# A change to a kernel

A Trainium2 kernel in raw Bass. Each change is traced through the code before it is run; then its result is given, and at the end why.

## The inputs

The reference program's inputs, by name, type and shape:

~~~text
x: float32 [4096, 256]
adj: int32 [4096, 4096]
L0_gnn_W_self: float32 [256, 256]
L0_gnn_b_self: float32 [256]
L0_gnn_W_nb: float32 [256, 256]
L0_gnn_b_nb: float32 [256]
L0_gnn_W_comb: float32 [512, 256]
L0_gnn_b_comb: float32 [256]
L0_ffn_Wg: float32 [256, 8]
L0_ffn_bg: float32 [8]
L0_ffn_W1: float32 [8, 256, 256]
L0_ffn_b1: float32 [8, 256]
L0_ffn_W2: float32 [8, 256, 256]
L0_ffn_b2: float32 [8, 256]
~~~

## The kernel

This version passes the check below. Parts that the changes do not touch are left out, as marked.

~~~python
from contextlib import ExitStack
import concourse.bass as bass
from concourse import mybir
ALU = mybir.AluOpType
ACT = mybir.ActivationFunctionType
AX = mybir.AxisListType
F32 = mybir.dt.float32
F16 = mybir.dt.float16
F8 = mybir.dt.float8e4
I32 = mybir.dt.int32
U32 = mybir.dt.uint32
RED = bass.bass_isa.ReduceOp
P = 128
Q = 32
G = P // Q
EPS = 1e-5
XS = 2.0 ** 11
def gnn_moe_kernel(nc, x, adj, W_self, b_self, W_nb, b_nb, W_comb, b_comb, Wg, bg, W1, b1, W2, b2, out):
    N, D = x.shape
    E, _, H = W1.shape
    NT = N // P
    B = 4
    NG = NT // B
    KT = D // P
    NQ = N // G
    TT = 2 * P
    CAP = N + TT
    ET = -(-((2 * N + E * (TT - 1)) // TT) // B) * B
    DUM = ET - 2 * N // TT
    RW = 2 * D + 2
    assert D == H == 2 * P and N % (G * P) == 0 and E == 8 and B == 4
    xs_dram = nc.dram_tensor("dispatched", (E * CAP + DUM * TT, RW), F16, kind="Internal").ap()
    yp_dram = nc.dram_tensor("pair_out", (2 * N + (E + DUM) * TT, D), F32, kind="Internal").ap()
    x_v = x.rearrange("(g k c e) d -> g k c (e d)", g=G, k=NG, c=Q, e=B)
    out_v = out.rearrange("(g k c e) d -> g k c (e d)", g=G, k=NG, c=Q, e=B)
    adj_v = adj.rearrange("(b k r e) (g j) -> k e g r b j", b=G, k=NG, r=Q, e=B, g=G)
    yp_v = yp_dram[0:2 * N, :].rearrange("(g k c e) d -> g k c (e d)", g=G, k=NG, c=Q, e=2 * B)
    with ExitStack() as ctx:
        def sb(name, shape, dt):
            return ctx.enter_context(nc.sbuf_tensor(name, shape, dt))
        def sem(name):
            return ctx.enter_context(nc.semaphore(name))
        bank = [ctx.enter_context(nc.psum_tensor(f"bank{i}", [P, 512], F32)) for i in range(8)]
        acc = bank[0:2]
        zbank = bank[0:2] + bank[4:6]
        tps = bank[2:4]
        fold = bank[4:6]
        wps = bank[6:8]
        cbank = bank[7]
        lbank, rbank, tbank = bank[4:6], bank[7], bank[6]
        x_sb = sb("x_sb", [P, NT, D], F32)
        rows = sb("rows", [P, NT * RW], F16)
        row16 = rows[:, :].rearrange("p (t d) -> p t d", t=NT)
        self_sb = rows[:, :].bitcast(F32).rearrange("p (t d) -> p t d", t=NT)
        z_flat = sb("z_flat", [P, NT * (D + 1)], F16)
        z_hi = z_flat[:, :].rearrange("p (t d) -> p t d", t=NT)
        z_lo = sb("z_lo", [P, NT, D], F16)
        stage = sb("stage", [P, 4, 2, NQ], I32)
        mask = sb("mask", [P, 2, G, NQ], F8)
        maskT = sb("maskT", [P, 4, G * NQ], F8)
# ... lines 61 to 94 left out
        both = sb("both", [P, B, E], F16)
# ... lines 96 to 119 left out
        shs = sb("shs", [P, E], F32)
        sc2 = sb("sc2", [P, E], F32)
        cntt = sb("cntt", [P, E], F32)
        nti = sb("nti", [P, E], F32)
        cinc = sb("cinc", [P, E], F32)
        coef = sb("coef", [P, E], F32)
        onesE = sb("onesE", [P, E], F32)
        texp = sb("texp", [P, ET], F32)
        tjmp = sb("tjmp", [P, ET], F32)
        padf = sb("padf", [P, E], F32)
        tab = sb("tab", [P, 2, ET], I32)
        padrow = sb("padrow", [P, E], I32)
        pad = sb("pad", [P, 2, 2 * D], F16)
        padn = sb("padn", [P, E + DUM, 2], I32)
        mask16 = mask[:, :, :, :].rearrange("p a b c -> p (a b c)").bitcast(F16)
        wf = mask16[:, 0:4 * KT * D].rearrange("p (q t n) -> p q t n", q=2, t=KT)
        hl = mask16[:, 4 * KT * D:4 * KT * D + 8 * D].rearrange("p (a n) -> p a n", a=4)
        b2_bc = z_flat[:, :].bitcast(F32)[:, 0:E * H].rearrange("p (e n) -> p e n", e=E)
        ring = stage[:, :, :, :].rearrange("p a b c -> p (a b c)").bitcast(F32)
        cuts = [0]
        def cut(n):
            cuts[0] += n
            assert cuts[0] <= 8 * NQ
            return ring[:, cuts[0] - n:cuts[0]]
        wraw = cut(4 * KT * D).rearrange("p (w t n) -> p w t n", w=4, t=KT)
# ... lines 145 to 148 left out
        R = 4
        erow = cut(R * RW).bitcast(F16).rearrange("p (a s n) -> p a s n", a=R, s=2)
        ehid = cut(2 * TT * KT).rearrange("p (a t n) -> p a t n", a=2, t=KT)
        ehl = cut(2 * TT * KT).bitcast(F16).rearrange("p (a q t n) -> p a q t n", a=2, q=2, t=KT)
        exT = cut(2 * TT * KT).bitcast(F16).rearrange("p (a q n) -> p a (q n)", a=2, q=4)
# ... lines 154 to 158 left out
        ysb = self_sb[:, 0:2 * R, 0:D].rearrange("p (a s) n -> p a s n", s=2)
# ... lines 160 to 177 left out
        s_dg, s_ts, s_x1, s_s2, s_ve2, s_rs2, s_rx2 = (sem(n) for n in (
            "degree_chain", "acc_read", "x1_made", "stats2_chain", "variance2", "rstd2", "scale2"))
        s_xh2, s_hi2, s_lo2, s_tp2, s_xT2, s_lgp = (sem(n) for n in (
            "normalised2", "hi2", "lo2", "transposed2", "transposed2_copied", "logits_product"))
        s_lg = sem("logits")
        s_rc, s_both, s_sl, s_rkp, s_slot = (sem(n) for n in ("route_chain", "one_hots", "slot_chain", "ranks", "slots"))
        s_id, s_sc = sem("pair_numbers"), [sem("first_dispatched"), sem("second_dispatched")]
        s_ew, s_emx, s_emr, s_ech, s_es, s_et, s_eh, s_el = (sem(n) for n in (
            "expert_weights_loaded", "expert_max", "expert_max_all", "expert_chain", "expert_scales", "expert_scaled",
            "expert_hi", "expert_lo"))
        s_tot, s_tch, s_tab, s_padw, s_dum = (sem(n) for n in (
            "totals", "table_chain", "tables", "pads_written", "dummies_written"))
        s_wd, s_wx, s_wc, s_wm = sem("logit_gap"), sem("gap_exp"), sem("mix_chain"), sem("mix_weights")
        s_er = [sem(f"expert_rows_loaded{i}") for i in range(R)]
        s_etp, s_exT, s_ehp, s_eg, s_ehi, s_elo, s_eyp, s_ey = (sem(n) for n in (
            "e_transposed", "e_transposed_copied", "e_hidden_product", "e_hidden", "e_hidden_hi", "e_hidden_lo",
            "e_out_product", "e_out"))
        s_ysc = [sem(f"outputs_scattered{i}") for i in range(R)]
        s_yl, s_o1, s_o2, s_out = [sem("pairs_loaded0"), sem("pairs_loaded1")], sem("first_added"), sem("second_added"), sem("out_written")
        class Chain:
            def __init__(self, eng, s, base):
                self.eng, self.s, self.base, self.n = eng, s, base, 0
            def __call__(self, ins):
                self.n += 1
                ins.then_inc(self.s, 1)
                self.eng.wait_ge(self.s, self.base + self.n)
        def flat(a, t):
            return a[:, at(t), :].rearrange("p o n -> p (o n)")
        def spread(a, n=B):
            return a[:, :].rearrange("p (o e) -> p o e", o=1).to_broadcast((P, n, E))
        def at(t, n=1):
            return slice(t, t + n) if isinstance(t, int) else bass.ds(t, n)
        def div(t, u, known, lag, n):
            return (known - lag) // n if known is not None else (B // n) * kreg[0] + (u - lag) // n
        kreg = [None]
        X1, NORM, LOGIT, SCORE, HOT, SLOT = 3, 4, 6, 9, 12, 15
        EMAX, ESCALE, ESPLIT = 4, 5, 6
        GATE_STEPS = NT + SLOT - B + 1
        def steps(eng, step, peel, end, total=None, tail=0):
            total = NT if total is None else total
            for t in range(B * peel):
                step(t, t, t)
            with eng.Fori(peel, total // B - tail) as k:
                kreg[0] = k
                for e in range(B):
                    step(B * k + e, e, None)
            for t in range(total - B * tail, end):
                step(t, t, t)
        def live(known, lag, total=None):
            total = NT if total is None else total
            return known is None or 0 <= known - lag < total
        def write_pads(eng, to, n, s):
            to = to.rearrange("(p s) n -> p s n", s=2)
            eng.dma_start(to[:, :, 0:2 * D], pad[:, :, :]).then_inc(s, 16)
            eng.dma_start(to[:, :, 2 * D:RW].bitcast(I32).rearrange("p s o -> p (s o)"), padn[:, n, :],
                          allow_slow_non_contiguous=True).then_inc(s, 16)
        def apart(eng):
            eng.nop(nofuse=True)
        block = ctx.enter_context(nc.Block())
        @block.sync
        def _(sp):
            def load_x(k, s):
                for g in range(G):
                    sp.dma_start(x_sb[Q * g:Q * g + Q, B * k:B * k + B, :].rearrange("p e d -> p (e d)"),
                                 x_v[g, k]).then_inc(s, 16)
            load_x(0, s_x[0])
            for w, m in enumerate((W_self, W_nb)):
                sp.dma_start(wraw[:, w], m.rearrange("(t p) n -> p t n", p=P)).then_inc(s_w, 16)
            sp.dma_start(wraw[:, 2:4].rearrange("p w t n -> p (w t) n"),
                         W_comb.rearrange("(t p) n -> p t n", p=P)).then_inc(s_w, 16)
            for k in range(1, NG):
                load_x(k, s_x[min(k, 3)])
            def load_adj(t, u, known):
                for h in range(2):
                    s = 2 * (u % 2) + h
                    if known is None or known >= 2:
                        sp.wait_ge((s_mD, s_mA)[h], t - 1)
                    for g in range(G):
                        if known is not None:
                            src = adj_v[t // B, t % B, g]
                        else:
                            src = adj_v[bass.ds(kreg[0], 1), u, g].rearrange("o r b j -> (o r) b j")
                        sp.dma_start(stage[Q * g:Q * g + Q, s], src[:, 2 * h:2 * h + 2, :]).then_inc(s_adj[s], 16)
            sp.wait_ge(s_cp, 1)
            sp.wait_ge(s_wf, 2)
            steps(sp, load_adj, 1, NT)
            sp.wait_ge(s_pad, 2)
            sp.wait_ge(s_tab, 2)
            for e in range(E):
                row = sp.value_load(padrow[0:1, e:e + 1], min_val=0, max_val=E * CAP - TT)
                write_pads(sp, xs_dram[bass.ds(row, TT), :], e, s_padw)
            sp.wait_ge(s_padw, 32 * E)
            sp.wait_ge(s_dum, 32 * DUM)
            for c in range(2):
                sp.wait_ge(s_sc[c], 16 * NT)
            def load_rows(t, u, known):
                a = u % R
                if known is None or known >= R:
                    sp.wait_ge(s_ysc[a], 32 * div(t, u, known, 0, R))
                row = sp.value_load(tab[0:1, 0, at(t)], min_val=0, max_val=E * CAP + (DUM - 1) * TT)
                sp.dma_start(erow[:, a], xs_dram[bass.ds(row, TT), :].rearrange("(p s) n -> p s n", s=2)).then_inc(s_er[a], 16)
            steps(sp, load_rows, 1, ET, ET)
            for a in range(R):
                sp.wait_ge(s_ysc[a], 32 * (ET // R))
            def load_pairs(k, par, first):
                if not first:
                    sp.wait_ge(s_o2, B * (k - 1))
                    apart(sp)
                for g in range(G):
                    src = yp_v[g, k] if first else yp_v[g, at(k)].rearrange("o c n -> (o c) n")
                    sp.dma_start(yin[Q * g:Q * g + Q, par].rearrange("p e k n -> p (e k n)"), src).then_inc(s_yl[par], 16)
            for k in range(2):
                load_pairs(k, k, True)
            with sp.Fori(1, NG // 2) as kk:
                for par in range(2):
                    load_pairs(2 * kk + par, par, False)
            sp.wait_ge(s_out, 16 * G * NG)
        @block.gpsimd
        def _(pool):
            gp = nc.gpsimd
            pool.dma_start(bcol[:, 0, :], b_self.rearrange("(t p) -> p t", p=P), allow_slow_non_contiguous=True).then_inc(s_small, 16)
            pool.dma_start(bcol[:, 1, :], b_nb.rearrange("(t p) -> p t", p=P), allow_slow_non_contiguous=True).then_inc(s_small, 16)
            pool.dma_start(bc_bc[:, :], b_comb.rearrange("(o n) -> o n", o=1).to_broadcast((P, D))).then_inc(s_small, 16)
            pool.dma_start(bg_bc[:, :], bg.rearrange("(o n) -> o n", o=1).to_broadcast((P, E))).then_inc(s_small, 16)
            pool.dma_start(wg_f[:, :, :], Wg.rearrange("(t p) n -> p t n", p=P)).then_inc(s_small, 16)
            gp.iota(diff[:, :], [[1, P]], base=0, channel_multiplier=-1).then_inc(s_io, 1)
            gp.memset(mhalf[:, :], -0.5).then_inc(s_io, 1)
            small = dict(channel_multiplier=0, allow_small_or_imprecise_dtypes=True)
            gp.iota(iota8[:, :], [[1, E]], base=0, **small).then_inc(s_io, 1)
            gp.iota(region[:, :], [[CAP, E]], base=0, **small).then_inc(s_io, 1)
            for g in range(G):
                pool.wait_ge(s_io, 4 + g)
                gp.iota(pid[Q * g:Q * g + Q, :, :], [[2 * P, NG], [2, B], [1, 2]], base=2 * NQ * g,
                        channel_multiplier=2 * B).then_inc(s_io, 1)
            pool.wait_ge(s_io, 8)
            gp.memset(pad[:, :, :], 0.0).then_inc(s_pad, 1)
            gp.iota(padn[:, :, :], [[TT, E + DUM], [1, 2]], base=2 * N, channel_multiplier=2).then_inc(s_pad, 1)
            def rstd(k):
                pool.wait_ge(s_ve, k + 1)
                gp.tensor_tensor(rs[:, 0, B * k:B * k + B], ve[:, 0, B * k:B * k + B], mhalf[:, :], ALU.pow).then_inc(s_rs, 1)
            rstd(0)
            pool.wait_ge(s_fmx, 2)
            gp.partition_all_reduce(fmr[:, :], fmx[:, :], P, RED.absmax).then_inc(s_fmr, 1)
            for k in range(1, NG):
                rstd(k)
            for e in range(E):
                pool.dma_start(b1c[:, e, :], b1[e].rearrange("(t p) -> p t", p=P), allow_slow_non_contiguous=True).then_inc(s_b12, 16)
            pool.wait_ge(s_pad, 2)
            for q in range(DUM):
                write_pads(pool, xs_dram[E * CAP + q * TT:E * CAP + (q + 1) * TT, :], E + q, s_dum)
            def expert_load(k):
                if k:
                    pool.wait_ge(s_el, 2 * k)
                for w, m in enumerate((W1, W2)):
                    pool.dma_start(wst[:, w], m[k].rearrange("(t p) n -> p t n", p=P)).then_inc(s_ew, 16)
            def expert_max(k):
                pool.wait_ge(s_emx, k + 1)
                gp.partition_all_reduce(emr[:, :], emx[:, :], P, RED.absmax).then_inc(s_emr, 1)
            def expert_scale(k):
                pool.wait_ge(s_es, k + 1)
                for w in range(2):
                    gp.tensor_scalar(wst[:, w], wst[:, w], s12[:, w:w + 1], None, ALU.mult).then_inc(s_et, 1)
            def expert_split(k):
                pool.wait_ge(s_et, 2 * k + 2)
                for w in range(2):
                    gp.tensor_copy(w12[:, k, w, 0], wst[:, w]).then_inc(s_eh, 1)
                pool.wait_ge(s_eh, 2 * k + 2)
                for w in range(2):
                    gp.tensor_tensor(w12[:, k, w, 1], wst[:, w], w12[:, k, w, 0], ALU.subtract).then_inc(s_el, 1)
            def numbers(k, c):
                gp.tensor_copy(self_sb[:, B * k:B * k + B, D:D + 1].bitcast(I32), pid[:, B * k:B * k + B, c:c + 1]).then_inc(s_id, 1)
            def dispatch(k, c):
                if c == 0:
                    pool.wait_ge(s_lo2, B * k + B)
                    pool.wait_ge(s_hi2, B * k + B)
                    pool.wait_ge(s_slot, k + 1)
                else:
                    pool.wait_ge(s_sc[0], 16 * B * (k + 1))
                numbers(k, c)
                pool.wait_ge(s_id, 2 * k + c + 1)
                for t in range(B * k, B * k + B):
                    gp.indirect_dma_start(
                        out=xs_dram[:, :], out_offset=bass.IndirectOffsetOnAxis(ap=slot[:, t, c:c + 1], axis=0),
                        in_=self_sb[:, t, :].bitcast(F16), in_offset=None).then_inc(s_sc[c], 16)
            expert_load(0)
            for s in range(GATE_STEPS + 1):
                if 0 <= s - X1 < NT:
                    t = s - X1
                    pool.wait_ge(s_ve2, t + 1)
                    gp.tensor_tensor(rs[:, 1, t:t + 1], ve[:, 1, t:t + 1], mhalf[:, 0:1], ALU.pow).then_inc(s_rs2, 1)
                for lag, part in ((EMAX, expert_max), (ESCALE, expert_scale), (ESPLIT, expert_split)):
                    if 0 <= s - lag < NT and (s - lag) % B == 0:
                        part((s - lag) // B)
                        if part is expert_split and s - lag + B < NT:
                            expert_load((s - lag) // B + 1)
                if s == NT + X1:
                    pool.wait_ge(s_mm, NT)
                    gp.iota(q256[:, :, :], [[0, E], [TT, N // TT]], base=0, **small).then_inc(s_iot, 1)
                    gp.iota(tio[:, :, :], [[1, ET], [0, E]], base=0, **small).then_inc(s_iot, 1)
                    pool.dma_start(b2_bc[:, :, :].rearrange("p e n -> p (e n)"),
                                   b2.rearrange("(o e) n -> o (e n)", o=1).to_broadcast((P, E * H))).then_inc(s_b2, 16)
                if s >= SLOT and s % B == SLOT % B:
                    dispatch((s - SLOT) // B, 0)
                if s > SLOT and s % B == (SLOT + 1) % B:
                    dispatch((s - SLOT) // B, 1)
            def scatter(t, u, known):
                pool.wait_ge(s_ey, t + 1)
                apart(pool)
                for s in range(2):
                    gp.indirect_dma_start(
                        out=yp_dram[:, :], out_offset=bass.IndirectOffsetOnAxis(
                            ap=erow[:, u % R, s, 2 * D:RW].bitcast(I32), axis=0),
                        in_=ysb[:, u % R, s, :], in_offset=None).then_inc(s_ysc[u % R], 16)
            steps(pool, scatter, 0, ET, ET)
        @block.scalar
        def _(act):
            sc = nc.scalar
            def setup_step(t, u, known):
                if live(known, 0):
                    if known is None or known >= 2:
                        act.wait_ge(s_lo, t - 1)
                    act.wait_ge(s_nb, div(t, u, known, 0, B) + 1)
                    sc.activation(xh[:, u % 2, :], flat(x_sb, t), ACT.Identity, bias=nbx[:, at(t)],
                                  scale=rs[:, 0, at(t)]).then_inc(s_xh, 1)
                    if known is None or known >= 4:
                        act.wait_ge(s_tp, t - 3)
                    act.wait_ge(s_xh, t + 1)
                    sc.copy(hl[:, u % 4, 0:D], xh[:, u % 2, :]).then_inc(s_hi, 1)
                if live(known, 2):
                    act.wait_ge(s_tp, t - 1)
                    if known is None or known >= 6:
                        act.wait_ge(s_zp, t - 5)
                    sc.copy(xT[:, (u - 2) % 4, :], tp16[(u - 2) % 2]).then_inc(s_xT, 1)
                if live(known, 4):
                    act.wait_ge(s_zp, t - 3)
                    sc.mul(z_hi[:, at(t - 4), 0:D].rearrange("p o d -> p (o d)"), zbank[(u - 4) % 4][:, D:2 * D],
                           2.0 ** -19).then_inc(s_zhi, 1)
            steps(act, setup_step, 2, NT + 4)
            def main_step(t, u, known):
                if live(known, 0):
                    s = 2 * (u % 2) + 1
                    act.wait_ge(s_adj[s], 64 * (div(t, u, known, 0, 2) + 1))
                    if known is None or known >= 2:
                        act.wait_ge(s_T, t - 1)
                    apart(act)
                    sc.activation(mask[:, u % 2, 2:4, :], stage[:, s], ACT.Sigmoid, bias=m100[:, 0:1], scale=200.0,
                                  saturate=False).then_inc(s_mA, 1)
                if live(known, NORM):
                    act.wait_ge(s_xh2, t - NORM + 1)
                    sc.copy(row16[:, at(t - NORM), 0:D].rearrange("p o d -> p (o d)"), xh[:, (u - NORM) % 2, :]).then_inc(s_hi2, 1)
                if live(known, LOGIT):
                    act.wait_ge(s_tp2, t - LOGIT + 1)
                    if known is None or known - LOGIT >= 4:
                        act.wait_ge(s_lgp, t - LOGIT - 3)
                    sc.copy(xT[:, (u - LOGIT) % 4, :], tps[(u - LOGIT) % 2][:, :]).then_inc(s_xT2, 1)
            act.wait_ge(s_cst, 1)
            act.wait_ge(s_zp, NT)
            steps(act, main_step, 3, NT + LOGIT)
            act.wait_ge(s_wd, 1)
            sc.activation(wexp[:, :], wdif[:, :], ACT.Exp).then_inc(s_wx, 1)
            def expert_step(t, u, known):
                ex = act.value_load(tab[0:1, 1, at(t)], min_val=0, max_val=E - 1)
                act.wait_ge(s_ehp, t + 1)
                if known is None or known >= 2:
                    act.wait_ge(s_elo, t - 1)
                for h in range(KT):
                    sc.activation(ehid[:, u % 2, h, :], acc[u % 2][:, TT * h:TT * h + TT], ACT.Gelu,
                                  bias=b1c[:, bass.ds(ex, 1), h], scale=sc1[:, bass.ds(ex, 1)]).then_inc(s_eg, 1)
                act.wait_ge(s_eg, 2 * t + 2)
                if known is None or known >= 2:
                    act.wait_ge(s_eyp, t - 1)
                sc.activation(ehl[:, u % 2, 0].rearrange("p t n -> p (t n)"), ehid[:, u % 2].rearrange("p t n -> p (t n)"),
                              ACT.Copy, scale=shs[:, bass.ds(ex, 1)]).then_inc(s_ehi, 1)
            act.wait_ge(s_tab, 2)
            act.wait_ge(s_b12, 16 * E)
            steps(act, expert_step, 1, ET, ET)
            with act.Fori(0, NG) as k:
                act.wait_ge(s_o2, B * k + B)
                for g in range(G):
                    act.dma_start(out_v[g, bass.ds(k, 1)].rearrange("o c n -> (o c) n"),
                                  x_sb[Q * g:Q * g + Q, bass.ds(B * k, B), :].rearrange("p e d -> p (e d)")).then_inc(s_out, 16)
        @block.vector
        def _(dve):
            v = nc.vector
            def stats_a(k):
                for e in range(B):
                    v.bn_stats(st6[:, 0, e, :], flat(x_sb, B * k + e)).then_inc(s_st, 1)
                dve.wait_ge(s_st, 2 * B * k + B)
                for e in range(B):
                    if e == 0:
                        apart(dve)
                    v.bn_aggr(mv[:, e, :], st6[:, 0, e, :]).then_inc(s_st, 1)
                dve.wait_ge(s_st, 2 * B * (k + 1))
                v.tensor_scalar(ve[:, 0, at(B * k, B)], mv[:, :, 1],
                                EPS, XS ** -2, ALU.add, ALU.mult).then_inc(s_ve, 1)
            def stats_b(k):
                dve.wait_ge(s_rs, k + 1)
                v.scalar_tensor_tensor(nbx[:, at(B * k, B)], mv[:, :, 0],
                                       -1.0, rs[:, 0, at(B * k, B)], ALU.mult, ALU.mult).then_inc(s_nb, 1)
            def powers(ch, out_, inv, mx):
                ch(v.tensor_scalar(mx, mx, 1e-30, None, ALU.max))
                ch(v.tensor_scalar(out_.bitcast(U32), mx.bitcast(U32), 0x7F800000, None, ALU.bitwise_and))
                ch(v.reciprocal(inv, out_))
# ... lines 481 to 503 left out
            dve.wait_ge(s_wsum, KT)
            v.tensor_reduce(fmx[:, 0:1], wsum[:, :, :].rearrange("p t n -> p (t n)"), AX.X, ALU.max, apply_absolute_value=True).then_inc(s_fmx, 1)
            v.tensor_reduce(fmx[:, 1:2], wg_f[:, :, :].rearrange("p t n -> p (t n)"), AX.X, ALU.max, apply_absolute_value=True).then_inc(s_fmx, 1)
            dve.wait_ge(s_cp, 1)
            v.tensor_tensor(const_bc[:, :], cbank[:, 0:D], bc_bc[:, :], ALU.add).then_inc(s_cb, 1)
# ... lines 509 to 541 left out
            def main_step(t, u, known):
# ... lines 543 to 549 left out
                if live(known, X1):
                    j, p, r = t - X1, acc[(u - X1) % 2], (u - X1) % 4
                    dve.wait_ge(s_mm, j + 1)
                    v.tensor_scalar(sdeg[:, r:r + 1], p[:, D:D + 1], 1.0, scw[:, 4:5], ALU.max, ALU.mult).then_inc(s_dg, 1)
                if live(known, 0):
                    s = 2 * (u % 2)
                    dve.wait_ge(s_adj[s], 64 * (div(t, u, known, 0, 2) + 1))
                    apart(dve)
                    v.tensor_scalar(mask[:, u % 2, 0:2, :], stage[:, s], 0.0, None, ALU.is_gt, saturate=False).then_inc(s_mD, 1)
# ... lines 559 to 569 left out
                if live(known, X1):
                    dve.wait_ge(s_ts, j + 1)
                    v.scalar_tensor_tensor(flat(x_sb, j), tsum[:, r % 2, :], 0.0, flat(x_sb, j), ALU.max, ALU.add).then_inc(s_x1, 1)
                if live(known, 0):
                    dve.wait_ge(s_mD, t + 1)
# ... lines 575 to 600 left out
            def expert_max(k):
                dve.wait_ge(s_ew, 32 * (k + 1))
                dve.wait_ge(s_b12, 16 * E)
                for w in range(2):
                    v.tensor_reduce(emx[:, w:w + 1], wst[:, w].rearrange("p t n -> p (t n)"), AX.X, ALU.max, apply_absolute_value=True)
                v.tensor_reduce(emx[:, 2:3], flat(b1c, k), AX.X, ALU.max, apply_absolute_value=True).then_inc(s_emx, 1)
            def expert_scales(k):
                dve.wait_ge(s_emr, k + 1)
                ch = Chain(dve, s_ech, 4 * k)
                v.tensor_copy(ecl[:, 0:2], emr[:, 0:2])
                ch(v.scalar_tensor_tensor(ecl[:, 2:3], emr[:, 0:1], float(D), emr[:, 2:3], ALU.mult, ALU.add))
                powers(ch, ep2[:, :], ein[:, :], ecl[:, :])
                v.tensor_scalar(sc1[:, at(k)], ep2[:, 0:1], 2.0 ** -14 / XS, None, ALU.mult)
                v.tensor_scalar(shs[:, at(k)], ein[:, 2:3], 2.0 ** 14, None, ALU.mult)
                v.scalar_tensor_tensor(sc2[:, at(k)], ep2[:, 2:3], 2.0 ** -28, ep2[:, 1:2], ALU.mult, ALU.mult)
                v.tensor_scalar(s12[:, :], ein[:, 0:2], 2.0 ** 14, None, ALU.mult).then_inc(s_es, 1)
# ... lines 617 to 639 left out
            HN = 6 + B - 1
            def slots(k):
                dve.wait_ge(s_rkp, k + 1)
                ch = Chain(dve, s_sl, 3 * k)
                ch(v.tensor_tensor(rk[:, :, :], rbank[:, 0:B * E].rearrange("p (b e) -> p b e", b=B), spread(region), ALU.add))
                for c in range(2):
                    last = v.tensor_tensor(pick[:, c], hot[:, c], rk[:, :, :], ALU.mult)
                ch(last)
                ch(v.tensor_reduce(slotf[:, :, :], pick[:, :, :, :], AX.X, ALU.add))
                v.tensor_copy(slot[:, at(B * k, B), :].rearrange("p t c -> p c t"), slotf[:, :, :]).then_inc(s_slot, 1)
# ... lines 650 to 657 left out
            ch(v.tensor_scalar(coef[:, :], nti[:, :], -float(TT), float(CAP), ALU.mult, ALU.add))
            ch(v.tensor_tensor(tge[:, :, :], tio[:, :, :], spread(cinc, ET), ALU.is_ge))
            ch(v.tensor_tensor(tgc[:, :, :], tge[:, :, :], spread(coef, ET), ALU.mult))
            ch(v.tensor_reduce(tjmp[:, :], tgc[:, :, :], AX.X, ALU.add))
            ch(v.tensor_reduce(texp[:, :], tge[:, :, :], AX.X, ALU.add))
            v.scalar_tensor_tensor(tab[:, 0, :], tio[:, :, 0], float(TT), tjmp[:, :], ALU.mult, ALU.add)
            v.tensor_scalar(tab[:, 1, :], texp[:, :], float(E - 1), None, ALU.min).then_inc(s_tab, 1)
            v.tensor_tensor(padrow[:, :], cntt[:, :], region[:, :], ALU.add).then_inc(s_tab, 1)
            v.tensor_tensor(wdif[:, :], m12[:, :, 1], m12[:, :, 0], ALU.subtract).then_inc(s_wd, 1)
            dve.wait_ge(s_wx, 1)
            ch(v.tensor_scalar(wden[:, :], wexp[:, :], 1.0, None, ALU.add))
            ch(v.reciprocal(wts[:, 0, :], wden[:, :]))
            v.tensor_tensor(wts[:, 1, :], wexp[:, :], wts[:, 0, :], ALU.mult).then_inc(s_wm, 1)
            def expert_step(t, u, known):
                if live(known, 0, ET):
                    dve.wait_ge(s_etp, t + 1)
                    if known is None or known >= 2:
                        dve.wait_ge(s_ehp, t - 1)
                    v.tensor_copy(exT[:, u % 2, :], etp16[u % 2]).then_inc(s_exT, 1)
                if live(known, 3, ET):
                    j, a = t - 3, (u - 3) % R
                    ex = dve.value_load(tab[0:1, 1, at(j)], min_val=0, max_val=E - 1)
                    dve.wait_ge(s_eyp, j + 1)
                    if known is None or known - 3 >= R:
                        dve.wait_ge(s_ysc[a], 32 * div(t, u, known, 3, R))
                    v.scalar_tensor_tensor(ysb[:, a, :, :], fold[(u - 3) % 2][:, :].rearrange("p (s n) -> p s n", s=2),
                                           sc2[:, bass.ds(ex, 1)], b2_bc[:, bass.ds(ex, 1), :].to_broadcast((P, 2, H)),
                                           ALU.mult, ALU.add).then_inc(s_ey, 1)
                if live(known, 1, ET):
                    j, r = t - 1, (u - 1) % 2
                    ex = dve.value_load(tab[0:1, 1, at(j)], min_val=0, max_val=E - 1)
                    dve.wait_ge(s_ehi, j + 1)
                    v.scalar_tensor_tensor(ehl[:, r, 1].rearrange("p t n -> p (t n)"), ehid[:, r].rearrange("p t n -> p (t n)"),
                                           shs[:, bass.ds(ex, 1)], ehl[:, r, 0].rearrange("p t n -> p (t n)"),
                                           ALU.mult, ALU.subtract).then_inc(s_elo, 1)
            dve.wait_ge(s_b2, 16)
            steps(dve, expert_step, 2, ET + 3, ET)
            def combine(k, kk, par):
                dve.wait_ge(s_yl[par], 16 * G * (kk + 1))
                for e in range(B):
                    t = B * k + e
                    v.scalar_tensor_tensor(flat(x_sb, t), yin[:, par, e, 0, :], wts[:, 0, at(t)], flat(x_sb, t), ALU.mult, ALU.add).then_inc(s_o1, 1)
                for e in range(B):
                    t = B * k + e
                    dve.wait_ge(s_o1, B * (k + 1))
                    v.scalar_tensor_tensor(flat(x_sb, t), yin[:, par, e, 1, :], wts[:, 1, at(t)], flat(x_sb, t), ALU.mult, ALU.add).then_inc(s_o2, 1)
# ... lines 704 to 708 left out
        def _(pe):
            mm = nc.tensor.matmul
            PARTS = ((0, 0), (1, 0), (0, 1))
            pe.wait_ge(s_idt, 1)
            pe.wait_ge(s_w, 48)
            for w in range(2):
                for kt in range(KT):
                    for dt in range(KT):
                        last = nc.tensor.transpose(wps[w][:, kt * D + dt * P:kt * D + dt * P + P],
                                                   wraw[:, w, dt, kt * P:kt * P + P], identf[:, :])
                last.then_inc(s_wtp, 1)
            pe.wait_ge(s_wtc, 2)
            for dt in range(KT):
                for w in range(2):
                    for kt in range(KT):
                        last = mm(fold[dt][:, w * D:w * D + D], wT[:, w, kt, dt * P:dt * P + P], wraw[:, 2 + w, kt, :],
                                  start=(kt == 0), stop=(kt == KT - 1))
            last.then_inc(s_fold, 1)
            pe.wait_ge(s_bb, 2 * KT)
            for w in range(2):
                for kt in range(KT):
                    last = mm(cbank[:, 0:D], bbig[:, w, kt, :], wraw[:, 2 + w, kt, :],
                              start=(w + kt == 0), stop=(w + kt == KT))
            last.then_inc(s_cp, 1)
            def setup_step(t, u, known):
                if live(known, 1):
# ... lines 735 to 738 left out
                    for q in range(2 * KT):
                        last = nc.tensor.transpose(b_[:, q * P:q * P + P], hl[:, (u - 1) % 4, q * P:q * P + P], ident[:, :])
                    last.then_inc(s_tp, 1)
                if live(known, 3):
                    pe.wait_ge(s_xT, t - 2)
# ... lines 744 to 746 left out
                    for xp, wp in PARTS:
                        for kt in range(KT):
                            last = mm(zbank[(u - 3) % 4][:, :], xT[:, (u - 3) % 4, (xp * KT + kt) * P:(xp * KT + kt + 1) * P],
                                      wf[:, wp, kt, :], start=(n == 0), stop=(n == 3 * KT - 1))
                            n += 1
                    last.then_inc(s_zp, 1)
            pe.wait_ge(s_idt, 2)
            pe.wait_ge(s_wf, 2)
            pe.wait_ge(s_wsum, KT)
            steps(pe, setup_step, 2, NT + 3)
            def neighbours(u, half):
                n = NT // 2
                for i in range(n * half, n * half + n):
                    a = maskT8[u % 4][:, i // B, :, i % B]
                    mm(acc[u % 2][:, 0:D + 1], a, z_hi[:, i, :], start=(i == 0), stop=False)
                    last = mm(acc[u % 2][:, 0:D], a, z_lo[:, i, :], start=False, stop=(i == NT - 1))
                return last
            def main_step(t, u, known):
# ... lines 765 to 770 left out
                if live(known, NORM):
# ... lines 772 to 775 left out
                    for q in range(2 * KT):
                        last = mm(tps[(u - NORM) % 2][:, q * P:q * P + P],
                                  row16[:, at(j), q * P:q * P + P].rearrange("p o d -> p (o d)"), ident[:, :],
                                  start=True, stop=True)
                    last.then_inc(s_tp2, 1)
                if live(known, 0):
                    neighbours(u, 1).then_inc(s_mm, 1)
                if live(known, LOGIT):
# ... lines 784 to 788 left out
                    for xp, wp in PARTS:
                        for kt in range(KT):
                            last = mm(lbank[(u - LOGIT) % 2][:, 0:E], xT[:, (u - LOGIT) % 4, (xp * KT + kt) * P:(xp * KT + kt + 1) * P],
                                      wg_s[:, wp, kt, :], start=(n == 0), stop=(n == 3 * KT - 1))
                            n += 1
                    last.then_inc(s_lgp, 1)
                if u % B == HOT % B and live(known, HOT):
                    k = div(t, u, known, HOT, B)
                    pe.wait_ge(s_both, k + 1)
                    mm(rbank[:, 0:B * E], upper[:, :], both[:, :, :].rearrange("p b e -> p (b e)"), start=True, stop=False)
                    mm(rbank[:, 0:B * E], ones[:, :], base[:, 0:B, :].rearrange("p b e -> p (b e)"), start=False, stop=True).then_inc(s_rkp, 1)
            pe.wait_ge(s_self, NT)
            pe.wait_ge(s_zlo, NT)
            pe.wait_ge(s_xT, NT)
            pe.wait_ge(s_cst, 4)
            pe.wait_ge(s_wf, 4)
            pe.wait_ge(s_cb, 1)
            steps(pe, main_step, 3, NT + HOT - B + 1)
            mm(tbank[:, 0:E], ones[:, :], base[:, B, :], start=True, stop=True).then_inc(s_tot, 1)
            def expert_step(t, u, known):
                if live(known, 0, ET):
                    a = u % R
                    pe.wait_ge(s_er[a], 16 * (div(t, u, known, 0, R) + 1))
                    if known is None or known >= 2:
                        pe.wait_ge(s_exT, t - 1)
                    for q in range(2 * KT):
                        for s in range(2):
                            last = nc.tensor.transpose(etp16[u % 2][:, q * TT + s * P:q * TT + s * P + P],
                                                       erow[:, a, s, q * P:q * P + P], ident[:, :])
                    last.then_inc(s_etp, 1)
                if live(known, 1, ET):
                    j, r = t - 1, (u - 1) % 2
                    ex = pe.value_load(tab[0:1, 1, at(j)], min_val=0, max_val=E - 1)
                    pe.wait_ge(s_exT, j + 1)
                    if known is None or known - 1 >= 2:
                        pe.wait_ge(s_eg, 2 * j - 2)
                    for h in range(KT):
                        n = 0
                        for xp, wp in PARTS:
                            for kt in range(KT):
                                w = w12[:, bass.ds(ex, 1), 0, wp, kt, h * P:h * P + P].rearrange("p o n -> p (o n)")
                                last = mm(acc[r][:, h * TT:h * TT + TT], w, exT[:, r, (xp * KT + kt) * TT:(xp * KT + kt + 1) * TT],
                                          start=(n == 0), stop=(n == 3 * KT - 1))
                                n += 1
                    last.then_inc(s_ehp, 1)
                if live(known, 2, ET):
                    j, r = t - 2, (u - 2) % 2
                    ex = pe.value_load(tab[0:1, 1, at(j)], min_val=0, max_val=E - 1)
                    pe.wait_ge(s_elo, j + 1)
                    if known is None or known - 2 >= 2:
                        pe.wait_ge(s_ey, j - 1)
                    for s in range(2):
                        n = 0
                        for xp, wp in PARTS:
                            for kt in range(KT):
                                w = w12[:, bass.ds(ex, 1), 1, wp, kt, :].rearrange("p o n -> p (o n)")
                                last = mm(fold[r][:, s * H:s * H + H], ehl[:, r, xp, kt, s * P:s * P + P], w,
                                          start=(n == 0), stop=(n == 3 * KT - 1))
                                n += 1
                    last.then_inc(s_eyp, 1)
            pe.wait_ge(s_tab, 2)
            pe.wait_ge(s_el, 2 * E)
            steps(pe, expert_step, 1, ET + 2, ET)
_INS = ['x', 'adj', 'L0_gnn_W_self', 'L0_gnn_b_self', 'L0_gnn_W_nb', 'L0_gnn_b_nb', 'L0_gnn_W_comb', 'L0_gnn_b_comb',
        'L0_ffn_Wg', 'L0_ffn_bg', 'L0_ffn_W1', 'L0_ffn_b1', 'L0_ffn_W2', 'L0_ffn_b2']
def kernel(**inputs):
# ... lines 855 to 860 left out
    for name in _INS:
        a = _np.ascontiguousarray(inputs[name])
        arrays[f"in_{name}_dram"] = a
        args.append(nc.dram_tensor(f"in_{name}_dram", a.shape, _mybir.dt.from_np(a.dtype), kind="ExternalInput").ap())
    args.append(nc.dram_tensor("out_0_dram", inputs['x'].shape, _mybir.dt.float32, kind="ExternalOutput").ap())
# ... lines 866 to 869 left out
~~~

## The check

Each version is built for the chip and then run in the instruction-level simulator with its race detector on. The run must end, and the outputs must be finite and agree with the reference within bounds. A version can fail by a data race, a semaphore race, a deadlock, NaN or inf, wrong values, a read of memory that it has not written, or a refusal by the build. The simulator fills memory that was never written with NaN and refuses most reads of bytes that still belong to an earlier tile.

## Change 1, to the kernel above

~~~diff
--- before.py
+++ after.py
@@ -129,6 +129,7 @@
         padf = sb("padf", [P, E], F32)
         tab = sb("tab", [P, 2, ET], I32)
         padrow = sb("padrow", [P, E], I32)
+        enum = sb("enum", [P, 4, 2], I32)
         pad = sb("pad", [P, 2, 2 * D], F16)
         padn = sb("padn", [P, E + DUM, 2], I32)
         mask16 = mask[:, :, :, :].rearrange("p a b c -> p (a b c)").bitcast(F16)
@@ -189,8 +190,8 @@
             "totals", "table_chain", "tables", "pads_written", "dummies_written"))
         s_wd, s_wx, s_wc, s_wm = sem("logit_gap"), sem("gap_exp"), sem("mix_chain"), sem("mix_weights")
         s_er = [sem(f"expert_rows_loaded{i}") for i in range(R)]
-        s_etp, s_exT, s_ehp, s_eg, s_ehi, s_elo, s_eyp, s_ey = (sem(n) for n in (
-            "e_transposed", "e_transposed_copied", "e_hidden_product", "e_hidden", "e_hidden_hi", "e_hidden_lo",
+        s_etp, s_idc, s_exT, s_ehp, s_eg, s_ehi, s_elo, s_eyp, s_ey = (sem(n) for n in (
+            "e_transposed", "e_numbers_copied", "e_transposed_copied", "e_hidden_product", "e_hidden", "e_hidden_hi", "e_hidden_lo",
             "e_out_product", "e_out"))
         s_ysc = [sem(f"outputs_scattered{i}") for i in range(R)]
         s_yl, s_o1, s_o2, s_out = [sem("pairs_loaded0"), sem("pairs_loaded1")], sem("first_added"), sem("second_added"), sem("out_written")
@@ -231,6 +232,16 @@
             eng.dma_start(to[:, :, 0:2 * D], pad[:, :, :]).then_inc(s, 16)
             eng.dma_start(to[:, :, 2 * D:RW].bitcast(I32).rearrange("p s o -> p (s o)"), padn[:, n, :],
                           allow_slow_non_contiguous=True).then_inc(s, 16)
+        def load_experts(eng, held, lags, t, u, known):
+            kept = {j: r for j, r in held.get("tiles", {}).items() if u > 0}
+            held["tiles"] = {}
+            for lag in lags:
+                if live(known, lag, ET):
+                    held[lag] = kept.get(u - lag)
+                    if held[lag] is None:
+                        held[lag] = eng.value_load(tab[0:1, 1, at(t - lag)], min_val=0, max_val=E - 1)
+                    kept[u - lag] = held[lag]
+            held["tiles"] = {j: r for j, r in kept.items() if j > u - max(lags)}
         def apart(eng):
             eng.nop(nofuse=True)
         block = ctx.enter_context(nc.Block())
@@ -273,7 +284,9 @@
             def load_rows(t, u, known):
                 a = u % R
                 if known is None or known >= R:
-                    sp.wait_ge(s_ysc[a], 32 * div(t, u, known, 0, R))
+                    sp.wait_ge(s_etp, t - R + 1)
+                    sp.wait_ge(s_idc, t - R + 1)
+                    apart(sp)
                 row = sp.value_load(tab[0:1, 0, at(t)], min_val=0, max_val=E * CAP + (DUM - 1) * TT)
                 sp.dma_start(erow[:, a], xs_dram[bass.ds(row, TT), :].rearrange("(p s) n -> p s n", s=2)).then_inc(s_er[a], 16)
             steps(sp, load_rows, 1, ET, ET)
@@ -381,14 +394,23 @@
                 if s > SLOT and s % B == (SLOT + 1) % B:
                     dispatch((s - SLOT) // B, 1)
             def scatter(t, u, known):
-                pool.wait_ge(s_ey, t + 1)
-                apart(pool)
-                for s in range(2):
-                    gp.indirect_dma_start(
-                        out=yp_dram[:, :], out_offset=bass.IndirectOffsetOnAxis(
-                            ap=erow[:, u % R, s, 2 * D:RW].bitcast(I32), axis=0),
-                        in_=ysb[:, u % R, s, :], in_offset=None).then_inc(s_ysc[u % R], 16)
-            steps(pool, scatter, 0, ET, ET)
+                if live(known, 3, ET):
+                    a = (u - 3) % R
+                    pool.wait_ge(s_idc, t - 2)
+                    pool.wait_ge(s_ey, t - 2)
+                    apart(pool)
+                    for s in range(2):
+                        gp.indirect_dma_start(
+                            out=yp_dram[:, :], out_offset=bass.IndirectOffsetOnAxis(ap=enum[:, a, s:s + 1], axis=0),
+                            in_=ysb[:, a, s, :], in_offset=None).then_inc(s_ysc[a], 16)
+                if live(known, 0, ET):
+                    a = u % R
+                    if known is None or known >= R:
+                        pool.wait_ge(s_ysc[a], 32 * div(t, u, known, 0, R))
+                    pool.wait_ge(s_er[a], 16 * (div(t, u, known, 0, R) + 1))
+                    apart(pool)
+                    gp.tensor_copy(enum[:, a, :], erow[:, a, :, 2 * D:RW].bitcast(I32).rearrange("p s o -> p (s o)")).then_inc(s_idc, 1)
+            steps(pool, scatter, 1, ET + 3, ET)
         @block.scalar
         def _(act):
             sc = nc.scalar
@@ -437,10 +459,10 @@
             sc.activation(wexp[:, :], wdif[:, :], ACT.Exp).then_inc(s_wx, 1)
             def expert_step(t, u, known):
                 ex = act.value_load(tab[0:1, 1, at(t)], min_val=0, max_val=E - 1)
-                act.wait_ge(s_ehp, t + 1)
                 if known is None or known >= 2:
                     act.wait_ge(s_elo, t - 1)
                 for h in range(KT):
+                    act.wait_ge(s_ehp, 2 * t + h + 1)
                     sc.activation(ehid[:, u % 2, h, :], acc[u % 2][:, TT * h:TT * h + TT], ACT.Gelu,
                                   bias=b1c[:, bass.ds(ex, 1), h], scale=sc1[:, bass.ds(ex, 1)]).then_inc(s_eg, 1)
                 act.wait_ge(s_eg, 2 * t + 2)
@@ -668,15 +690,16 @@
             ch(v.tensor_scalar(wden[:, :], wexp[:, :], 1.0, None, ALU.add))
             ch(v.reciprocal(wts[:, 0, :], wden[:, :]))
             v.tensor_tensor(wts[:, 1, :], wexp[:, :], wts[:, 0, :], ALU.mult).then_inc(s_wm, 1)
+            expert_of = {}
             def expert_step(t, u, known):
+                load_experts(dve, expert_of, (1, 3), t, u, known)
                 if live(known, 0, ET):
                     dve.wait_ge(s_etp, t + 1)
                     if known is None or known >= 2:
-                        dve.wait_ge(s_ehp, t - 1)
+                        dve.wait_ge(s_ehp, 2 * t - 2)
                     v.tensor_copy(exT[:, u % 2, :], etp16[u % 2]).then_inc(s_exT, 1)
                 if live(known, 3, ET):
-                    j, a = t - 3, (u - 3) % R
-                    ex = dve.value_load(tab[0:1, 1, at(j)], min_val=0, max_val=E - 1)
+                    j, a, ex = t - 3, (u - 3) % R, expert_of[3]
                     dve.wait_ge(s_eyp, j + 1)
                     if known is None or known - 3 >= R:
                         dve.wait_ge(s_ysc[a], 32 * div(t, u, known, 3, R))
@@ -684,8 +707,7 @@
                                            sc2[:, bass.ds(ex, 1)], b2_bc[:, bass.ds(ex, 1), :].to_broadcast((P, 2, H)),
                                            ALU.mult, ALU.add).then_inc(s_ey, 1)
                 if live(known, 1, ET):
-                    j, r = t - 1, (u - 1) % 2
-                    ex = dve.value_load(tab[0:1, 1, at(j)], min_val=0, max_val=E - 1)
+                    j, r, ex = t - 1, (u - 1) % 2, expert_of[1]
                     dve.wait_ge(s_ehi, j + 1)
                     v.scalar_tensor_tensor(ehl[:, r, 1].rearrange("p t n -> p (t n)"), ehid[:, r].rearrange("p t n -> p (t n)"),
                                            shs[:, bass.ds(ex, 1)], ehl[:, r, 0].rearrange("p t n -> p (t n)"),
@@ -805,7 +827,9 @@
             pe.wait_ge(s_cb, 1)
             steps(pe, main_step, 3, NT + HOT - B + 1)
             mm(tbank[:, 0:E], ones[:, :], base[:, B, :], start=True, stop=True).then_inc(s_tot, 1)
+            expert_of = {}
             def expert_step(t, u, known):
+                load_experts(pe, expert_of, (1, 2), t, u, known)
                 if live(known, 0, ET):
                     a = u % R
                     pe.wait_ge(s_er[a], 16 * (div(t, u, known, 0, R) + 1))
@@ -818,10 +842,10 @@
                     last.then_inc(s_etp, 1)
                 if live(known, 1, ET):
                     j, r = t - 1, (u - 1) % 2
-                    ex = pe.value_load(tab[0:1, 1, at(j)], min_val=0, max_val=E - 1)
                     pe.wait_ge(s_exT, j + 1)
                     if known is None or known - 1 >= 2:
                         pe.wait_ge(s_eg, 2 * j - 2)
+                    ex = expert_of[1]
                     for h in range(KT):
                         n = 0
                         for xp, wp in PARTS:
@@ -830,10 +854,10 @@
                                 last = mm(acc[r][:, h * TT:h * TT + TT], w, exT[:, r, (xp * KT + kt) * TT:(xp * KT + kt + 1) * TT],
                                           start=(n == 0), stop=(n == 3 * KT - 1))
                                 n += 1
-                    last.then_inc(s_ehp, 1)
+                        last.then_inc(s_ehp, 1)
                 if live(known, 2, ET):
                     j, r = t - 2, (u - 2) % 2
-                    ex = pe.value_load(tab[0:1, 1, at(j)], min_val=0, max_val=E - 1)
+                    ex = expert_of[2]
                     pe.wait_ge(s_elo, j + 1)
                     if known is None or known - 2 >= 2:
                         pe.wait_ge(s_ey, j - 1)
~~~

### Trace

1. The diff, in order.
   - `enum` [P,4,2] I32 is new in SBUF, 32 bytes per partition.
   - `s_idc` is a new semaphore.
   - `load_experts` is a new helper that keeps expert numbers across steps.
   - `load_rows`: the `s_ysc[a]` wait gives way to waits on `s_etp` and `s_idc`; it touches `erow`.
   - `scatter`: now lags by 3, reads offsets from `enum`, and copies them from `erow` at lag 0; peel 1, end ET+3.
   - ACT `expert_step`: `s_ehp` is waited per half, `2 * t + h + 1`; it touches `acc`.
   - DVE: `load_experts` with lags (1, 3), and the `exT` wait becomes `2 * t - 2`.
   - PE: `load_experts` with lags (1, 2); `last.then_inc(s_ehp, 1)` moves inside the `h` loop.

2. `erow` reuse. Readers are now the PE transposes, then `s_etp`, and the Pool copy, then `s_idc`. For t=4, SP waits for both at 1, so tile 0 is read by both. For t=9 it waits for 6, so tile 5 (same slot 1) is done. The scatter no longer reads `erow`. Could SP's later increment satisfy an older `s_er[a]` wait? PE and Pool both pass their wait at 16*(n+1) before producing the counts SP needs, so no.

3. `enum`. The source `erow[:, a, :, 2 * D:RW].bitcast(I32)` is [P,2,1] with row step 257 words, flattened to [P,2]. The start at 512 halves is word aligned, and Pool may use SBUF. Values are pair numbers written by `numbers` or `padn`. Write before read: the tile t-3 scatter waits `s_idc` at t-2; at t=3 that is 1, tile 0's copy. Overwrite: at t=4 Pool waits `s_ysc[0]` at 32, and tile 0's two scatters were issued at t=3. At t=9, slot 1 needs 64, from tiles 1 and 5, the latter issued at t=8. The full DMA count means completion, so the offsets are free.

4. Pool loop indices. Peeled t=0..3, loop from k=1, tail ET..ET+2. At u=0, `(u - 3) % R` is 1, and tile 4k-3 is in slot 1. At t=ET+2 the last tile ET-1 uses slot 3, since ET is a multiple of 4. Each slot ends at 32*(ET//R), matching SP's final wait. DVE still waits `s_ysc[a]` before overwriting `ysb`.

5. Does the shared Pool loop close a cycle? The Pool copy of tile t follows the scatter of t-3, which needs `s_ey` at t-2, made in DVE step t. That needs PE's transpose of t, which needs rows of t, which need `s_idc` for t-4. Tile t-4's copy needs `s_ey` of tile t-7, an earlier step. `ysb` reuse for tile t-3 needs the scatter of t-7, issued at Pool step t-4. Every arrow goes back, so no cycle appears.

6. `load_experts` by hand. PE in the loop at u=0: kept is cleared, keys -1 and -2 are loaded, and -1 stays. At u=1 key 0 loads tile 4k, and lag 2 finds key -1, tile 4k-1, correct. DVE at u=0 loads -1 and -3; at u=1, 0 and -2; at u=2, lag 3 finds -1, tile 4k-1, correct; at u=3 it finds 0. In the tail at t=ET the PE keys are ET-1 and ET-2, not the leftover 2, so both load; at ET+1 lag 2 finds ET-1. DVE finds ET-1 at ET+2 likewise. No value from the loop body is reused in the tail.

7. Moved `tab` reads. PE has `pe.wait_ge(s_tab, 2)` before the steps. DVE loads first at t=1, after step 0 waited `s_etp` at 1; that count comes from PE after its `s_tab` wait, so DVE's own write is complete. This closes.

8. `s_ehp` counts. Tile t ends at 2t+2. DVE before rewriting `exT` needs tile t-2 done: 2(t-2)+2 = 2t-2, right. ACT at t=0 waits 1 then 2; at t=5, 11 then 12. `s_eg` still gives two per tile, and PE's `2 * j - 2` covers tile j-2. The numbers agree.

9. What does the earlier wait allow? `acc = bank[0:2]`, each [P,512] F32, thus 2 KiB per partition: one bank. PE writes `acc[r][:, h * TT:h * TT + TT]`: h=0 is columns 0..255 and h=1 columns 256..511 of the same bank. After the sixth matmul of h=0, `s_ehp` becomes 1 for tile 0. PE has no wait before h=1 and goes on with six more matmuls into bank 0. ACT, with `s_ehp` at 1, runs Gelu reading `acc[0][:, 0:256]`, again bank 0, all 128 partitions.

10. Does anything hold them apart? For t=0 ACT waits only for the first half. For tile 5, bank 1, ACT waits `s_elo` at 4 and `s_ehp` at 11; PE's h=1 group waits on nothing further. `s_eg` guards only the tile two later. The columns are disjoint, so there is no byte overlap, and h=1's `start=True` clears bits but not the finished data of h=0. The Trainium skill's PSUM page, however, says a TensorE write and a ScalarE read in one bank and quadrant at once raise `PSUM_COLLISION` even at disjoint columns, and that guarding must be by bank. The former single increment after both halves gave that guard; it is gone.

11. Is overlap real in time? Six 256-column matmuls follow at once, each over 100 ns, while ACT starts as soon as the count lands. The accesses overlap on almost any schedule, from tile 0 on, and are unordered in any case.

12. Weighing: the `enum` path, row reuse, cached expert numbers and counts all close. The per-half `s_ehp` leaves PE's h=1 writes and ACT's h=0 read unordered in one PSUM bank. The forecast is a race report on a PSUM bank conflict in the first expert tile. The remaining doubt is whether the detector judges by bank or only by bytes.

Verdict before the run: it fails with a data race (chance of passing: 14 in 100).

### Result

The version failed with a data race.

~~~text
PsumBankConflict: PSUM bank conflict (core 0): Activation READ(bank0) and the earlier PE WRITE(bank0) both use PSUM bank 0, partitions 0-31, and nothing orders them: the earlier instruction is PE instruction #2753 and engine Activation is only synchronized with PE instructions through #2747.
Prior Instruction I-6088 :  PE Matmult out=[dt.float32@bank0_set+256:[[512, 128], [1, 256]]] in=[dt.float16@stage_set+8464:[[16384, 128], [1, 256]], dt.float16@w12_set:R[PE_tmp_6086][[16384, 128], [1, 128]]] start_tensor_calc=False stop_tensor_calc=True tile_size=(128, 128) tile_position=(0, 0)  update:S[e_hidden_product]++1
Current Instruction I-1792 : ACT Activation out=[dt.float32@stage_set+2056:[[8192, 128], [1, 256]]] in=[dt.float32@bank0_set:[[512, 128], [1, 256]], dt.float32@b1c_set:R[Activation_tmp_1786][[16, 128], [2, 1]], dt.float32@sc1_set:R[Activation_tmp_1790][[8, 128], [1, 1]], 0] func=ActivationFunctionType.Gelu  update:S[e_hidden]++1
~~~

## Trying a fix

Steps 9 and 10 found this. PE #2747 is the sixth `h=0` matmul, to which ACT is synchronised; #2753 ends `h=1` at `bank0_set+256`, while Activation I-1792 reads `bank0_set`. The halves need separate banks, with every bank's reads finished before PE writes there again.

~~~diff
--- before.py
+++ after.py
@@ -464,5 +464,5 @@
                 for h in range(KT):
                     act.wait_ge(s_ehp, 2 * t + h + 1)
-                    sc.activation(ehid[:, u % 2, h, :], acc[u % 2][:, TT * h:TT * h + TT], ACT.Gelu,
+                    sc.activation(ehid[:, u % 2, h, :], acc[h][:, TT * (u % 2):TT * (u % 2) + TT], ACT.Gelu,
                                   bias=b1c[:, bass.ds(ex, 1), h], scale=sc1[:, bass.ds(ex, 1)]).then_inc(s_eg, 1)
                 act.wait_ge(s_eg, 2 * t + 2)
@@ -844,13 +844,13 @@
                     j, r = t - 1, (u - 1) % 2
                     pe.wait_ge(s_exT, j + 1)
-                    if known is None or known - 1 >= 2:
-                        pe.wait_ge(s_eg, 2 * j - 2)
                     ex = expert_of[1]
                     for h in range(KT):
+                        if known is None or known - 1 >= 1:
+                            pe.wait_ge(s_eg, 2 * j + h - 1)
                         n = 0
                         for xp, wp in PARTS:
                             for kt in range(KT):
                                 w = w12[:, bass.ds(ex, 1), 0, wp, kt, h * P:h * P + P].rearrange("p o n -> p (o n)")
-                                last = mm(acc[r][:, h * TT:h * TT + TT], w, exT[:, r, (xp * KT + kt) * TT:(xp * KT + kt + 1) * TT],
+                                last = mm(acc[h][:, r * TT:r * TT + TT], w, exT[:, r, (xp * KT + kt) * TT:(xp * KT + kt + 1) * TT],
                                           start=(n == 0), stop=(n == 3 * KT - 1))
                                 n += 1
~~~

Half `h` now lives in bank `h`. Before tile j writes it, `s_eg` at 2j+h-1 covers tile j-1's read of that half: 1 and 2 for tile 1, 9 and 10 for tile 5. ACT's read of tile j-1 needs only earlier PE steps, so no cycle appears. Tile 0 now touches bank 1 too, which the `s_tab` wait should cover. A fault hidden in the `enum` path or in the mid-tile counts is the main risk. Chance of passing: 85 in 100.

The patched version passed the check.

The run confirms that the patch cures the fault: each half has its own bank, and the per-half `s_eg` wait orders ACT's read before PE's next write there; it was not run on a chip. It keeps the early start of Gelu, but PE now waits on tile j-1's read rather than tile j-2's. One wait of ACT for `2 * t + 2` before the `h` loop would also order the pair, without that early start.

## Why change 1 failed

The deciding rule is in the Trainium skill's PSUM page: TensorE and ScalarE must not use one bank and quadrant at the same time, disjoint columns included. Before the change, the single `s_ehp` increment after both halves kept ACT out until PE had finished with the bank.

A chip would be harmed too: that page measures `PSUM_COLLISION`, status 1004 and wrong data for ScalarE reads beside TensorE writes. This kernel on a chip: not run.

The trace in hindsight. The forecast was right. Steps 9 and 10 decided it, and they hold. The result settles step 12's doubt: the checker judges by bank, not only by bytes. The message does not name the tile; that it was the first one is likely. The patched version keeps the `enum` path, the row reuse and `load_experts`, and its pass supports steps 2 to 8, apart from step 8's `2 * j - 2`, which the patch replaced. Step 11's overlap in time was an estimate and was not needed, since the missing order alone was reported. No deciding step rested on left-out lines.

To carry over. When one completion count after a group of matmuls is split into a count per part, check that the parts lie in different PSUM banks or in different 32-partition quadrants, or that something else orders the reader against the later parts. Otherwise a reader on another engine, released by the first part, can meet PE's writes of the next even at disjoint columns.
